# A change to a kernel

A Trainium2 kernel in raw Bass. Each change is traced through the code before it is run; then its result is given, and at the end why.

## The inputs

From the reference program:

~~~python
kernel_name = 'mk_sandwich_d2_jaxref_r8_17ba9d'
~~~

The reference program's inputs, by name, type and shape:

~~~text
L0_attn_x: float32 [8, 512, 128]
L0_attn_Wq: float32 [128, 128]
L0_attn_Wk: float32 [128, 128]
L0_attn_Wv: float32 [128, 128]
L0_attn_Wu: float32 [128, 128]
L0_attn_bu: float32 [128]
L0_ffn_router_ln_scale: float32 [128]
L0_ffn_router_ln_bias: float32 [128]
L0_ffn_router_w: float32 [8, 128]
L0_ffn_router_b: float32 [8]
L0_ffn_expert_ln_scale: float32 [8, 128]
L0_ffn_expert_ln_bias: float32 [8, 128]
L0_ffn_w1: float32 [8, 512, 128]
L0_ffn_b1: float32 [8, 512]
L0_ffn_w2: float32 [8, 128, 512]
L0_ffn_b2: float32 [8, 128]
L1_attn_W_q: float32 [128, 128]
L1_attn_W_k: float32 [32, 128]
L1_attn_W_v: float32 [32, 128]
L1_attn_W_o: float32 [128, 128]
L1_ffn_W_r: float32 [128, 128]
L1_ffn_W_k: float32 [128, 128]
L1_ffn_W_v: float32 [128, 128]
L1_ffn_mu_r: float32 [128]
L1_ffn_mu_k: float32 [128]
~~~

## The kernel

This version passes the check below. Parts that the changes do not touch are left out, as marked.

~~~python
from contextlib import ExitStack
import numpy as np
import concourse.bass as bass
from concourse import mybir
F32 = mybir.dt.float32
BF16 = mybir.dt.bfloat16
F32R = mybir.dt.float32r
ALU = mybir.AluOpType
ACT = mybir.ActivationFunctionType
AX = mybir.AxisListType
NB = 8
T = 512
D = 128
NT = T // 128
NH = 16
HD = D // NH
HG = 4
NG = NH // HG
UNITS = NG * NT
# ... lines 20 to 29 left out
WCOLS = [("wq1", D), ("wk1", D), ("wv1", D), ("wu1", D), ("wq2", D), ("wk2", NG * HD), ("wv2", NG * HD),
# ... lines 31 to 33 left out
WAT, WN = {}, 0
for _name, _n in WCOLS:
    WAT[_name] = (WN, WN + _n)
    WN += _n
RCOLS = [("bu", D), ("router_b", NE), ("order", NE)]
RAT, RN = {}, 0
# ... lines 40 to 59 stand in the diff
def stages(b):
    s = set()
# ... lines 62 to 73 stand in the diff
    n += sum(1 for s in range(FIRST_STEP, b_int) for u in MISC if MISC[u][1] in stages(s))
    return (b - b_int) * len(MISC) + n if not isinstance(b, int) else n
def run_steps(eng, first, unit, after=None):
    def step(b, bi):
        for u in range(UNITS):
            unit(b, bi, u)
    for b in range(first, FULL[0]):
        step(b, b)
    with eng.Fori(FULL[0], FULL[1], 2) as i:
        step(i, FULL[0])
        step(i + 1, FULL[0] + 1)
    for b in range(FULL[1], LAST_STEP + 1):
        for u in range(UNITS):
# ... lines 87 to 91 left out
def build(nc, x_in, weights, rows, w1, w2, rope, fill, out):
    with ExitStack() as ctx:
# ... lines 94 to 134 left out
        MX = sb("MX", [128, 2, NG, NT, HG])
# ... lines 136 to 176 left out
        def rstd_of(pool, slot, eps, stats, ready, chain, base):
            pool.wait_ge(stats, ready)
            pool.tensor_tensor(ve[:, slot, :], mv[:, slot, :, 1], eps[:, :].to_broadcast([128, NT]),
                               ALU.add).then_inc(chain, 1)
# ... lines 181 to 222 left out
        def attention(tag, causal, kv_heads, wq, wk, wv, wo, bias, q_scale, k_scale, roped, fills, clears):
            S = {n: sem(f"{tag}_{n}") for n in (
                "pre_stats", "pre_rstd", "pre_ln", "y_ready", "post_stats", "post_rstd", "post_ln", "xr_ready", "misc_full", "misc_free", "split", "q_scratch", "k_scratch",
                "a_full", "a_free", "m_chain", "m_split", "b_full", "p_ready", "pv_done",
                "ot_ready", "rl_ready", "x_done", "rope_chain")}
            qk_loaded = [sem(f"{tag}_qk_loaded{g}") for g in range(NG)]
            m_loaded = [sem(f"{tag}_m_loaded{g}") for g in range(NG)]
# ... lines 230 to 239 left out
            def misc_evict(eng, b, bi, u):
                eng.wait_ge(S["misc_full"], misc_count(b, bi, u))
            def split(eng, b, bi, k):
                n = KROWS if k else D
                src = QS[0:n, k, :]
                eng.wait_ge(S["misc_free"], misc_count(b, bi, UNIT_OF["k" if k else "q"]))
                if not (isinstance(b, int) and b == FIRST_STEP):
                    eng.wait_ge(S["k_scratch" if k else "q_scratch"], (b + 2) * 16 * SPLITS)
                base = (b + 2) * 8 + k * 4
                cnt = [0]
                def link(ins):
                    cnt[0] += 1
                    ins.then_inc(S["split"], 1)
                    eng.wait_ge(S["split"], base + cnt[0])
                link(eng.tensor_tensor(SPL[0:n, k, 0, :], src, zero[0:n, :].to_broadcast([n, T]), ALU.add))
                link(eng.tensor_tensor(RES[0:n, :], src, SPL[0:n, k, 0, :], ALU.subtract))
                link(eng.tensor_tensor(SPL[0:n, k, 1, :], RES[0:n, :], zero[0:n, :].to_broadcast([n, T]), ALU.add))
                link(eng.tensor_tensor(SPL[0:n, k, 2, :], RES[0:n, :], SPL[0:n, k, 1, :], ALU.subtract))
            def tensor(pe):
                def misc(b, bi, u):
                    item = MISC[u][0]
                    n = misc_count(b, bi, u)
                    if not (isinstance(n, int) and n == 1):
                        pe.wait_ge(S["misc_free"], n - 1)
                    if item == "xT":
# ... lines 265 to 267 left out
                    elif item in ("q", "k"):
                        wt, n_out = (wq, D) if item == "q" else (wk, KROWS)
                        m = pe.matmul(PM[0:n_out, :], w(wt), XNT[:, bi % 2, :], start=True, stop=True)
                    elif item == "v":
                        for i in range(NT):
                            m = pe.matmul(PM[:, i * 128:i * 128 + KROWS], XNT[:, (bi + 1) % 2, i * 128:(i + 1) * 128],
# ... lines 274 to 280 stand in the diff
                                             MS[:, g % 2, i, :, :].rearrange("p c h -> p (c h)"), ident_b[:, :])
                    elif item[0:2] == "oT":
                        g = int(item[2])
                        ob = b - 1 if g == NG - 1 else b
                        pe.wait_ge(S["ot_ready"], ob * NG + g + 1)
                        for i in range(NT):
                            m = pe.transpose(PM[:, i * 128:(i + 1) * 128], OT[:, i * 128:(i + 1) * 128], ident)
                    elif item == "xoT":
# ... lines 289 to 294 left out
                    m.then_inc(S["misc_full"], 1)
                def values(b, bi, u):
                    g, t = divmod(u, NT)
                    pe.wait_ge(S["p_ready"], (b * UNITS + u + 1) * 2)
                    if t == 0 and not (isinstance(b, int) and b == 0 and g == 0):
                        pe.wait_ge(S["ot_ready"], b * NG + g)
# ... lines 301 to 305 left out
                def score_t(b, bi, u, half):
                    g, t = divmod(u, NT)
                    n = b * UNITS * 2 + u * 2 + half
                    if half == 0 and t == 0:
                        pe.wait_ge(m_loaded[g], (b + 1) * 16 * MAX_PARTS)
                    if not (isinstance(b, int) and b == 0 and u == 0):
                        pe.wait_ge(S["p_ready"], n - 1)
                    for j in range(2):
# ... lines 314 to 318 left out
                        if causal:
                            at = j * 512 + q0(t)
                            m = pe.matmul(PB[half][:, at:at + 128], mask_b[:, :], ident_b[:, :],
                                          start=False, stop=True)
                    m.then_inc(S["b_full"], 1)
                def score(b, bi, u, j):
                    g, t = divmod(u, NT)
                    h, i = g * HG + j, NT - 1 - t
                    n = b * UNITS * NT + u * NT + j
                    if isinstance(b, int) and b == 0 and u == 0 and j == 0:
                        pe.wait_ge(filled, fills)
                    if j == 0 and t == 0:
                        pe.wait_ge(qk_loaded[g], (b + 1) * 16 * QK_DMAS)
                    if not (isinstance(b, int) and b == 0 and u == 0 and j < 2):
                        pe.wait_ge(S["a_free"], n - 1)
                    m = pe.matmul(PA[j % 2][:, 0:keys(i)], QO[0:MAX_ROW, bi % 2, h, i * 128:(i + 1) * 128],
                                  KO[0:MAX_ROW, bi % 2, h // share, 0:keys(i)], start=True, stop=True)
# ... lines 336 to 357 stand in the diff
            def scalar(act):
                def evict(b, bi, u):
                    item, stage = MISC[u]
                    if stage not in stages(bi) or item not in ("xT", "q", "k", "v", "xoT"):
                        return
                    misc_evict(act, b, bi, u)
                    if item == "xT":
                        ins = nc.scalar.activation(XNT[:, bi % 2, :], PM[:, :], ACT.Copy)
                    elif item in ("q", "k"):
                        k = int(item == "k")
                        n_out = KROWS if k else D
                        if not (isinstance(b, int) and b == FIRST_STEP):
                            act.wait_ge(S["split"], (b + 1) * 8 + 4 * (k + 1))
                        ins = nc.scalar.activation(QS[0:n_out, k, :], PM[0:n_out, :], ACT.Copy,
                                                   scale=k_scale if k else q_scale)
                    elif item == "v":
                        if isinstance(b, int) and b == -1:
                            act.wait_ge(cleared, clears)
                        ins = nc.scalar.activation(
                            VO[:, (bi + 1) % 2, :, 0:kv_heads, 0:HD],
                            PM[:, :].rearrange("p (i h d) -> p i h d", i=NT, d=HD)[:, :, 0:kv_heads, :], ACT.Copy)
                    else:
                        ins = nc.scalar.activation(XOT[:, :], PM[:, :], ACT.Copy)
                    ins.then_inc(S["misc_free"], 1)
# ... lines 382 to 388 stand in the diff
                    g, t = divmod(u, NT)
                    for half in (0, 1):
                        if "attend" in st:
                            n = b * UNITS * 2 + u * 2 + half
                            act.wait_ge(S["b_full"], n + 1)
                            if half == 0 and not (isinstance(b, int) and b == 0 and u < 4):
                                act.wait_ge(S["pv_done"], b * UNITS + u - 3)
# ... lines 396 to 399 left out
                        if half == 0 and "attend" in st and t == 0 and g > 0:
                            first = isinstance(b, int) and b == 0 and g == 1
                            drain_group(b, bi, g - 1, None if first else
                                        misc_count(b, bi, UNIT_OF["oT3" if g == 1 else f"oT{g - 2}"]))
                        if half == 0 and "finish" in st and u == 0:
                            drain_group(b - 1, bi - 1, NG - 1, misc_count(b, bi, 0))
                    if u in MISC:
                        evict(b, bi, u)
                return unit
            def gpsimd(pool):
                def split_max(b, bi, g, read_before):
                    n = b * NG + g
                    pool.wait_ge(S["a_free"], (n + 1) * HG * NT)
                    if not (isinstance(b, int) and b == 0 and g == 0):
                        pool.wait_ge(S["m_split"], n)
                    if read_before is not None:
                        pool.wait_ge(S["misc_free"], read_before)
                    zeros_m = zero[:, :].unsqueeze(2).to_broadcast([128, NT, HG])
                    mx = MX[:, bi % 2, g, :, :]
                    pool.tensor_tensor(MS[:, g % 2, :, 0, :], zeros_m, mx, ALU.subtract).then_inc(S["m_chain"], 1)
                    pool.tensor_tensor(MR[:, :, :], zeros_m, mx, ALU.subtract).then_inc(S["m_chain"], 1)
                    pool.wait_ge(S["m_chain"], n * 2 + 2)
                    pool.tensor_tensor(MS[:, g % 2, :, 1, :], MR[:, :, :], MS[:, g % 2, :, 0, :],
                                       ALU.subtract).then_inc(S["m_split"], 1)
                def rotate(b, bi):
                    pool.wait_ge(S["pre_ln"], b + 3)
                    if not (isinstance(b, int) and b == FIRST_STEP):
                        pool.wait_ge(S["misc_free"], misc_count(b, bi, 0))
# ... lines 428 to 435 left out
                    pool.tensor_tensor(XR[:, :, 0:H], RT[:, 0], RT[:, 1], ALU.subtract).then_inc(S["rope_chain"], 1)
                    pool.wait_ge(S["rope_chain"], base + 3)
                    pool.tensor_tensor(RT[:, 0], xe, sin, ALU.mult).then_inc(S["rope_chain"], 1)
                    pool.tensor_tensor(RT[:, 1], xo, cos, ALU.mult).then_inc(S["rope_chain"], 1)
                    pool.wait_ge(S["rope_chain"], base + 5)
# ... lines 441 to 464 stand in the diff
                    g, t = divmod(u, NT)
                    i = NT - 1 - t
                    v.wait_ge(S["a_full"], b * UNITS * NT + u * NT + j + 1)
                    mx = MX[:, bi % 2, g, i, j:j + 1]
                    if causal:
                        nc.vector.memset(carry[:, j % 2:j % 2 + 1], 0.0)
                        ins = nc.vector.tensor_tensor_reduce(
                            out=MASKED[:, j % 2, 0:keys(i)], in0=PA[j % 2][:, 0:keys(i)],
                            in1=mask_w[:, T - keys(i):T], scale=1.0, scalar=-3e38, op0=ALU.add, op1=ALU.max,
                            accum_out=mx)
                    else:
                        ins = nc.vector.tensor_reduce(mx, PA[j % 2][:, 0:keys(i)], AX.X, ALU.max)
                    ins.then_inc(S["a_free"], 1)
                def project(b, bi, u, i):
# ... lines 479 to 484 left out
                    if 0 <= k < NT:
                        if k == 0:
                            if not (isinstance(b, int) and b == FIRST_STEP):
                                v.wait_ge(S["xr_ready"] if roped else S["misc_free"],
                                          b + 2 if roped else misc_count(b, bi, 0))
                            v.wait_ge(S["pre_rstd"], (b + 3) * 2)
                        normalise_tile(PRE, src, lambda i: XN[:, i, :], S["pre_ln"], k)
                def divide(b, bi, ob, g, part):
                    o = PM[:, :].rearrange("p (i h c) -> p i h c", i=NT, h=HG)
                    if part == 0:
                        nc.vector.reciprocal(RL[:, :, :], o[:, :, :, HD]).then_inc(S["rl_ready"], 1)
                    else:
                        v.wait_ge(S["rl_ready"], ob * NG + g + 1)
                        nc.vector.tensor_tensor(
                            XO[:, :, g * HG * HD:(g + 1) * HG * HD].rearrange("p i (h d) -> p i h d", d=HD),
                            o[:, :, :, 0:HD], RL[:, :, :].unsqueeze(3).to_broadcast([128, NT, HG, HD]),
                            ALU.mult).then_inc(S["misc_free"], 1)
                def read_item(b, bi, u, part):
                    item, stage = MISC[u]
                    if stage not in stages(bi):
                        return
                    if item[0:2] == "oT":
                        g = int(item[2])
                        if part == 0:
                            v.wait_ge(S["misc_full"], misc_count(b, bi, u))
                        divide(b, bi, b - 1 if g == NG - 1 else b, g, part)
# ... lines 511 to 517 stand in the diff
                    elif item == "out" and part == 0:
                        v.wait_ge(S["misc_full"], misc_count(b, bi, u))
                        pm = PM[:, :].rearrange("p (i d) -> p i d", i=NT)
                        if bias:
                            ins = nc.vector.tensor_tensor(
                                Y[:, :, :], pm, row(bias).unsqueeze(1).to_broadcast([128, NT, D]), ALU.add)
                        else:
                            ins = nc.vector.tensor_copy(Y[:, :, :], pm)
                        ins.then_inc(S["misc_free"], 1)
                def finish(b, bi, u, i):
                    y = lambda i: Y[:, i, :]
                    out_u = UNIT_OF["out"] + 1
                    k = (u - out_u) * NT + i
                    if 2 <= k < 2 + NT:
                        if k == 2:
                            v.wait_ge(S["misc_free"], misc_count(b, bi, UNIT_OF["out"]))
# ... lines 534 to 562 stand in the diff
                    sp.wait_ge(S["split"], (b + 2) * 8 + 4 * (k + 1))
                    heads = kv_heads if k else NH
                    for s in range(SPLITS):
                        dst = scratch["k" if k else "q"][bi % 2, s * HD:(s + 1) * HD, 0:heads * T]
                        sp.dma_start(dst.rearrange("d (h t) -> h d t", h=heads),
                                     SPL[0:heads * HD, k, s, :]).then_inc(S["k_scratch" if k else "q_scratch"], 16)
                def load_group(b, bi, g):
                    sp.wait_ge(S["q_scratch"], (b + 3) * 16 * SPLITS)
                    sp.wait_ge(S["k_scratch"], (b + 3) * 16 * SPLITS)
                    if "attend" in stages(bi):
                        sp.wait_ge(S["b_full"], (b * UNITS + (g + 1) * NT) * 2)
                    sk, sq = scratch["k"][bi % 2], scratch["q"][bi % 2]
                    n = SPLITS * HD
                    kc = slice(g * kg * T, (g + 1) * kg * T)
                    qc = slice(g * HG * T, (g + 1) * HG * T)
                    kd = KO[:, bi % 2].rearrange("p h t -> p (h t)")
                    qd = QO[:, bi % 2].rearrange("p h t -> p (h t)")
                    for s in range(SPLITS):
                        sp.dma_start(kd[n * s:n * (s + 1), kc], sk[:, kc]).then_inc(qk_loaded[g], 16)
                        cut = s * HD
                        sp.dma_start(qd[n * s:n * (s + 1) - cut, qc], sq[cut:n, qc]).then_inc(qk_loaded[g], 16)
                        if s:
                            sp.dma_start(qd[n * (s + 1) - cut:n * (s + 1), qc], sq[0:cut, qc]).then_inc(qk_loaded[g], 16)
                def load_max(mb, mbi, g, item):
                    sp.wait_ge(S["misc_free"], item)
                    for c in range(MAX_PARTS):
                        sp.dma_start(QO[MAX_ROW + c:MAX_ROW + c + 1, mbi % 2, g * HG:(g + 1) * HG, :],
# ... lines 590 to 614 stand in the diff
            "a1", False, NH, "wq1", "wk1", "wv1", "wu1", "bu", 128.0 ** -0.25, 128.0 ** -0.25, False, FILLED, CLEARED)
        TB = NB * NT
        def cols(at, shape, dt=F32):
            n = int(np.prod(shape))
            names = "abc"[:len(shape)]
            ap = arena[:, at:at + n]
# ... lines 621 to 624 left out
        def at(name, shape, offset, dt=F32R):
            return nc.alloc_sbuf_tensor_at(name, shape, dt, offset=offset)
        OPERAND = 2 * NH * T
        ZT = at("ZT", [128, NB * T], ops_at, F32)
        W1H = at("W1H", [128, NE * HID], ops_at + 2 * OPERAND)
        W2H = at("W2H", [128, NE * HID], ops_at + OPERAND)
        W1L, W2L = at("W1L", [128, NE * HID], w_at), at("W2L", [128, NE * HID], w_at + 4 * NE * HID)
# ... lines 632 to 645 left out
        def route_vector(v, s):
            if has_work(s, 4):
                b = s - 4
                v.wait_ge(r_lg_ps, b + 1)
                nc.vector.tensor_tensor(
                    LG[:, b * NT:(b + 1) * NT, :], PA[b % 2][:, 0:NT * NE].rearrange("p (t e) -> p t e", e=NE),
                    row("router_b").unsqueeze(1).to_broadcast([128, NT, NE]), ALU.add).then_inc(r_lg, 1)
# ... lines 653 to 675 left out
        def route_tensor(pe, s):
            if has_work(s, 3):
                b = s - 3
                pe.wait_ge(r_zr, b + 1)
                for i in range(NT):
                    m = pe.matmul(PA[b % 2][:, i * NE:(i + 1) * NE], ZRB[b % 2][:, i * 128:(i + 1) * 128],
                                  w("router_w"), start=True, stop=True)
                m.then_inc(r_lg_ps, 1)
            if has_work(s, 2):
                b = s - 2
                pe.wait_ge(r_ln2, b + 1)
                if b >= 2:
                    pe.wait_ge(r_lg, b - 1)
                for i in range(NT):
                    m = pe.transpose(PA[b % 2][:, i * 128:(i + 1) * 128], XR[:, i, :], ident)
                m.then_inc(r_zt_ps, 1)
        def route_scalar(act, s):
            if has_work(s, 2):
                b = s - 2
                act.wait_ge(r_zt_ps, b + 1)
                nc.scalar.activation(ZT[:, b * T:(b + 1) * T], PA[b % 2][:, :], ACT.Copy).then_inc(r_zt, 1)
                if b >= 2:
                    act.wait_ge(r_lg_ps, b - 1)
                nc.scalar.activation(ZRB[b % 2], PA[b % 2][:, :], ACT.Identity, bias=w("router_t"),
                                     scale=w("router_s")).then_inc(r_zr, 1)
# ... lines 701 to 707 left out
        def gates(v):
# ... lines 709 to 719 left out
            link(nc.vector.tensor_reduce(TOP, LG, AX.X, ALU.add))
# ... lines 721 to 729 left out
            link(nc.vector.scalar_tensor_tensor(out=REST, in0=SEL, scalar=-2.0, in1=LG, op0=ALU.mult, op1=ALU.add))
            highest(REST, TOP2, SEL2)
            link(nc.vector.tensor_tensor(SEL, SEL, SEL2, ALU.add))
            link(nc.vector.tensor_tensor(GT, SEL, LG, ALU.mult))
            link(nc.vector.tensor_tensor(TOP, TOP, TOP2, ALU.add))
            link(nc.vector.reciprocal(TOP, TOP))
            nc.vector.tensor_tensor(GT, GT, over_e(TOP), ALU.mult).then_inc(r_gates, 1)
            v.wait_ge(g_ps, 1)
            nc.vector.tensor_copy(GSB, PA[0][:, 0:256]).then_inc(g_sb, 1)
        with nc.Block() as block:
            @block.tensor
            def _(pe):
                pe.wait_ge(loaded_w, 16)
                pe.wait_ge(consts, CONSTS)
                def after(b, u):
                    if (b, u - 1) in ROUTE_AT:
                        route_tensor(pe, ROUTE_AT[b, u - 1])
                run_steps(pe, FIRST_STEP, tensor1(pe), after)
                for s in range(len(ROUTE_AT), ROUTE_STEPS):
                    route_tensor(pe, s)
                pe.wait_ge(r_gates, 1)
                for k in range(2):
                    m = pe.transpose(PA[0][:, k * 128:(k + 1) * 128],
                                     RT_FLAT[:, TB * NE + k * 128:TB * NE + (k + 1) * 128], ident)
                m.then_inc(g_ps, 1)
            @block.scalar
            def _(act):
                def after(b, u):
                    if (b, u - 2) in ROUTE_AT:
                        route_scalar(act, ROUTE_AT[b, u - 2])
                    if (b, u) == (NB - 1, 0):
                        act.wait_ge(loaded_mw, 32)
                    if (b, u) in W1_HIGH_AT:
                        weights_high(W1_HIGH_AT[b, u], W1, W1H)
                    if (b, u) in W2_HIGH_AT:
                        weights_high(W2_HIGH_AT[b, u], W2, W2H)
                run_steps(act, FIRST_STEP, scalar1(act), after)
                for s in range(len(ROUTE_AT), ROUTE_STEPS):
                    route_scalar(act, s)
                act.wait_ge(r_soft, 2)
                nc.scalar.activation(LG, LG, ACT.Exp).then_inc(r_exp, 1)
            @block.gpsimd
# ... lines 772 to 778 stand in the diff
                        route_gpsimd(pool, ROUTE_AT[b, u])
                    if (b, u) in W1_LOW_AT:
                        k = W1_LOW_AT[b, u]
                        weights_low(pool, k, W1, W1H, W1L, k + 1)
                run_steps(pool, FIRST_STEP + 1, unit, after)
                for k, s in enumerate(range(len(ROUTE_AT), ROUTE_STEPS)):
# ... lines 785 to 789 left out
            def _(v):
# ... lines 791 to 793 left out
                for u in range(4):
                    unit(FIRST_STEP, FIRST_STEP, u)
                clear_values(v, 0)
                for k in (0, 1):
                    split1(v, FIRST_STEP, FIRST_STEP, k)
                v.wait_ge(loaded_x, 16)
                v.wait_ge(loaded_tables, TABLES)
                def after(b, u):
                    if (b, u) in ROUTE_AT:
                        route_vector(v, ROUTE_AT[b, u])
                run_steps(v, FIRST_STEP + 1, unit, after)
                for s in range(len(ROUTE_AT), ROUTE_STEPS):
# ... lines 806 to 808 left out
            def _(sp):
                load_inputs(sp)
                unit = sync1(sp)
                for b in (FIRST_STEP, FIRST_STEP + 1):
                    for u in range(UNITS):
# ... lines 814 to 816 left out
                run_steps(sp, FIRST_STEP + 2, unit)
# ... lines 818 to 823 left out
        HH, HL = at("HH", [128, 2, HB, T], ops_at + 3 * OPERAND), at("HL", [128, 2, HB, T], arena_at)
        ZH, ZL = at("ZH", [128, 2, T], vo_at), at("ZL", [128, 2, T], vo_at + 8 * T)
        G = at("G", [128, 2, T], vo_at + 16 * T, F32)
        ZF = at("ZF", [128, T], vo_at + 24 * T, F32)
        AT = at("AT", [128, T], vo_at + 28 * T, F32)
# ... lines 829 to 836 left out
        def unless_first(b, cond=True):
            return not (isinstance(b, int) and b == 0) and cond
        S2, tensor2, scalar2, gpsimd2, vector2, sync2, _ = attention(
            "a2", True, NG, "wq2", "wk2", "wv2", "wo2", None, HD ** -0.5, 1.0, True, 2 * FILLED, 2 * CLEARED)
        def beside(unit, e):
            for u in BESIDE[e]:
                unit(FIRST_STEP, FIRST_STEP, u)
        with nc.Block() as block:
            def per_batch(eng, body):
                body(0)
                with eng.Fori(1, NB) as b:
                    body(b)
            @block.vector
            def _(v):
                def tokens(b, e):
# ... lines 852 to 854 left out
                    nc.vector.tensor_scalar(ZF[:, :], ZT[:, bass.ds(b * T, T)], w("expert_s")[:, e:e + 1],
                                            w("expert_t")[:, e:e + 1], ALU.mult, ALU.add).then_inc(e_zf, 1)
                def leftovers(b, e, k):
                    n = b * NE + e
                    if k == 0 and not (isinstance(n, int) and n < 2):
# ... lines 860 to 863 left out
                def gather(b, e):
# ... lines 865 to 872 left out
                    nc.vector.scalar_tensor_tensor(out=dst, in0=PV2[e % 2][:, :], scalar=w("b2")[:, e:e + 1],
                                                   in1=G[:, e % 2, :], op0=ALU.add, op1=ALU.mult).then_inc(e_yg, 1)
                    if e:
                        v.wait_ge(e_yg, n + 1)
                        nc.vector.tensor_tensor(AT[:, :], AT[:, :], YG, ALU.add).then_inc(e_acc, 1)
                def finish(b):
# ... lines 879 to 882 left out
                def add(b):
                    normalise(v, POST, lambda i: Y[:, i, :], lambda i: Y[:, i, :], e_rstd, (b + 1) * 2, e_ln)
                    v.wait_ge(e_ln, b + 1)
                    xb = X[:, bass.ds(b * T, T)]
                    nc.vector.tensor_tensor(xb, xb, Y[:, :, :].rearrange("p i d -> p (i d)"),
                                            ALU.add).then_inc(e_x, 1)
                def body(b, last=False):
                    for e in range(NE):
                        for k in range(HB):
# ... lines 892 to 901 left out
                            if k == 2 and e == 1 and unless_first(b):
                                finish(b - 1)
                            if k == 2 and e == 3 and unless_first(b):
                                add(b - 1)
# ... lines 906 to 917 left out
                finish(NB - 1)
                add(NB - 1)
                v.wait_ge(e_x, NB)
            @block.gpsimd
            def _(pool):
                def split_tokens(b, e):
                    n = b * NE + e
                    pool.wait_ge(e_zf, n + 1)
                    if not (isinstance(n, int) and n < 2):
                        pool.wait_ge(e_h_ps, (n - 1) * HB)
                    pool.tensor_tensor(ZH[:, e % 2, :], ZF[:, :], zero[:, :].to_broadcast([128, T]),
                                       ALU.add).then_inc(e_zh, 1)
# ... lines 930 to 951 left out
            def _(pe):
# ... lines 953 to 966 left out
                def output(b, e):
                    n = b * NE + e
                    if not (isinstance(n, int) and n < 2):
# ... lines 970 to 1003 left out
                pe.wait_ge(S2["misc_free"], misc_count(FIRST_STEP, FIRST_STEP, UNIT_OF["k"]))
                back(NB - 1)
            @block.scalar
            def _(act):
                def body(b, last=False):
                    for e in range(NE):
                        n = b * NE + e
                        for k in range(HB):
# ... lines 1012 to 1016 left out
                            if k == 0 and not (isinstance(n, int) and n < 2):
# ... lines 1018 to 1028 left out
            def _(sp):
                def body(b):
                    for e in range(NE):
                        n = b * NE + e
                        if not (isinstance(n, int) and n < 2):
                            sp.wait_ge(e_yg, n - 1)
# ... lines 1035 to 1041 stand in the diff
        SG = F[:, 6 * T:8 * T].rearrange("p (c t) -> p c t", c=2)
        YO = F[:, 8 * T:10 * T].rearrange("p (c i d) -> p c i d", c=2, i=NT)
        PR = F[:, 10 * T:12 * T].rearrange("p (k t) -> p k t", k=2)
        XS = F[:, 12 * T:13 * T + 2]
        f_const, f_stats, f_rstd, f_ln, f_xs_ps, f_xs, f_mix, f_k_ps, f_r_ps, f_k, f_k2, f_out_ps, f_sig, f_gated = (
            sem(n) for n in ("f_const", "f_stats", "f_rstd", "f_ln", "f_xs_ps", "f_xs", "f_mix", "f_k_ps", "f_r_ps",
# ... lines 1048 to 1050 left out
        def beside_attention(s):
            return s < len(MIX_AT)
# ... lines 1053 to 1056 left out
        def mix_constants(v):
            nc.vector.memset(XS[:, 0:2], 0.0).then_inc(f_const, 1)
            for k, name in enumerate(("mu_r", "mu_k")):
                nc.vector.tensor_scalar(MU[:, k:k + 1], w(name), -1.0, 1.0, ALU.mult, ALU.add).then_inc(f_const, 1)
        def mix_vector(v, s, part):
            if has_work(s, 4) and part == 0:
# ... lines 1063 to 1065 left out
            if has_work(s, 3) and part == 0:
# ... lines 1067 to 1077 left out
            if has_work(s, 1) and part == 0:
# ... lines 1079 to 1082 left out
            if has_work(s, 2) and part == 0:
# ... lines 1084 to 1087 left out
            if has_work(s, 1) and part == 1:
# ... lines 1089 to 1091 left out
                for k, name in enumerate(("mu_r", "mu_k")):
                    v.wait_ge(f_prev, b * 2 + k + 1)
                    nc.vector.scalar_tensor_tensor(
                        out=XM[:, b % 2, k, :], in0=XS[:, 2:T + 2], scalar=w(name), in1=PR[:, k, :],
                        op0=ALU.mult, op1=ALU.add).then_inc(f_mix, 1)
            if has_work(s, 0) and part == 1:
# ... lines 1098 to 1101 left out
        def mix_gpsimd(pool, s):
            if has_work(s, 4):
# ... lines 1104 to 1106 left out
                pool.tensor_tensor(xb, xb, YO[:, b % 2, :, :].rearrange("p i d -> p (i d)"), ALU.add).then_inc(f_x, 1)
# ... lines 1108 to 1112 left out
        def mix_tensor(pe, s, part):
            if has_work(s, 2) and part == 0:
# ... lines 1115 to 1125 left out
            if has_work(s, 1) and part == 1:
# ... lines 1127 to 1135 left out
            if has_work(s, 2) and part == 2:
# ... lines 1137 to 1146 left out
        def mix_scalar(act, s, part):
            if has_work(s, 2) and part == 0:
# ... lines 1149 to 1157 left out
            if has_work(s, 1) and part == 1:
                b = s - 1
                act.wait_ge(f_xs_ps, b + 1)
                act.wait_ge(*((f_mix, b * 2) if b else (f_const, 3)))
                nc.scalar.activation(XS[:, 2:T + 2], xs_bank(b)[:, :], ACT.Copy).then_inc(f_xs, 1)
                act.wait_ge(f_xs, b + 1)
                for k in range(2):
                    nc.scalar.activation(PR[:, k, :], XS[:, 1:T + 1], ACT.Identity,
                                         scale=MU[:, k:k + 1]).then_inc(f_prev, 1)
        def interleave(eng, mix, parts, offsets):
            def after(b, u):
                for part, offset in zip(parts, offsets):
                    at = (b, u - offset) if u >= offset else (b - 1, u - offset + UNITS)
                    if at in MIX_AT:
                        mix(eng, MIX_AT[at], part)
            return after
        def rest(eng, mix, parts):
            for s in range(len(MIX_AT), MIX_STEPS):
                for part in parts:
                    mix(eng, s, part)
        with nc.Block() as block:
            @block.tensor
            def _(pe):
                run_steps(pe, FIRST_STEP + 1, tensor2(pe), interleave(pe, mix_tensor, (0, 1, 2), (0, 1, 2)))
                rest(pe, mix_tensor, (0, 1, 2))
            @block.scalar
            def _(act):
                run_steps(act, FIRST_STEP + 1, scalar2(act), interleave(act, mix_scalar, (0, 1), (0, 1)))
                rest(act, mix_scalar, (0, 1))
            @block.gpsimd
            def _(pool):
                step = lambda pool, s, part: mix_gpsimd(pool, s)
                run_steps(pool, FIRST_STEP + 1, gpsimd2(pool), interleave(pool, step, (0,), (0,)))
                rest(pool, step, (0,))
            @block.vector
            def _(v):
# ... lines 1194 to 1202 left out
                run_steps(v, FIRST_STEP + 1, vector2(v), after)
                rest(v, mix_vector, (0, 1))
            @block.sync
            def _(sp):
                fill_operands(sp)
                unit = sync2(sp)
                unit(FIRST_STEP, FIRST_STEP, UNITS - 1)
                run_steps(sp, FIRST_STEP + 1, unit)
# ... lines 1211 to 1255 left out
~~~

## The check

Each version is built for the chip and then run in the instruction-level simulator with its race detector on. The run must end, and the outputs must be finite and agree with the reference within bounds. A version can fail by a data race, a semaphore race, a deadlock, NaN or inf, wrong values, a read of memory that it has not written, or a refusal by the build. The simulator fills memory that was never written with NaN and refuses most reads of bytes that still belong to an earlier tile.

## Change 1, to the kernel above

~~~diff
--- before.py
+++ after.py
@@ -40,20 +40,21 @@
 for _name, _n in RCOLS:
     RAT[_name] = (RN, RN + _n)
     RN += _n
-ROUTE_AT = {**{(NB - 1, 2 * s + 1): s for s in range(6)}, (NB, 5): 6}
+ROUTE_AT = {(NB - 1, 2): 0, (NB - 1, 6): 1, (NB - 1, 9): 2, (NB - 1, 11): 3, (NB - 1, 13): 4, (NB - 1, 15): 5,
+            (NB, 5): 6}
 ROUTE_STEPS = NB + 4
-MIX_AT = {(NB - 1, 1): 0, (NB - 1, 4): 1, (NB - 1, 8): 2, (NB - 1, 11): 3, (NB - 1, 15): 4, (NB, 5): 5}
+MIX_AT = {(NB - 1, 2): 0, (NB - 1, 7): 1, (NB - 1, 11): 2, (NB - 1, 15): 3, (NB, 5): 4}
 MIX_STEPS = NB + 4
 PIECES = 4
 PIECE = NE * HID // PIECES
 W1_HIGH_AT = {(NB - 1, 2 + 3 * k): k for k in range(PIECES)}
 W1_LOW_AT = {(NB - 1, 4 + 3 * k): k for k in range(PIECES)}
 W2_HIGH_AT = {(NB, 8 + k): k for k in range(PIECES)}
-BESIDE = {0: (0, 1), 1: (2, 3), 2: (4, 5), 3: (6,), 4: (7,), 5: (8,), 6: (9,), 7: ()}
-MISC = {2: ("oT3", "finish"), 3: ("xoT", "finish"), 4: ("xT", "project"), 5: ("oT0", "attend"),
-        6: ("q", "project"), 7: ("k", "project"), 8: ("m3", "attend"), 9: ("out", "finish"),
-        10: ("oT1", "attend"), 11: ("v", "score"), 12: ("m0", "score"), 13: ("m1", "score"),
-        14: ("m2", "score"), 15: ("oT2", "attend")}
+BESIDE = {0: (0, 1), 1: (2, 3), 2: (4, 5), 3: (6, 7, 8), 4: (9, 10), 5: (11,), 6: (), 7: ()}
+MISC = {1: ("m1", "attend"), 2: ("oT3", "finish"), 3: ("xoT", "finish"), 4: ("xT", "project"), 5: ("m2", "attend"),
+        6: ("out", "finish"), 7: ("oT0", "attend"), 8: ("q", "project"), 9: ("m3", "attend"), 10: ("k", "project"),
+        11: ("oT1", "attend"), 12: ("v", "prepare"), 13: ("m0", "prepare"), 14: ("oT2", "attend")}
+LEAD = 8
 UNIT_OF = {item: u for u, (item, _) in MISC.items()}
 FIRST_STEP, LAST_STEP = -2, NB
 FULL = (1, NB - 3)
@@ -62,12 +63,17 @@
     if b + 2 < NB:
         s.add("project")
     if 0 <= b + 1 < NB:
-        s.add("score")
+        s.add("prepare")
     if 0 <= b < NB:
         s.add("attend")
     if 0 <= b - 1:
         s.add("finish")
     return s
+def score_unit(b, b_int, u):
+    ahead = u >= UNITS - LEAD
+    if not 0 <= b_int + ahead < NB:
+        return None
+    return b + ahead, b_int + ahead, (u + LEAD) % UNITS
 def misc_count(b, b_int, unit):
     st = stages(b_int)
     n = sum(1 for u in MISC if u <= unit and MISC[u][1] in st)
@@ -274,7 +280,7 @@
                                           w(wv), start=True, stop=True)
                     elif item[0] == "m":
                         g = int(item[1])
-                        mb = b if item == "m3" else b + 1
+                        mb = b + 1 if item == "m0" else b
                         pe.wait_ge(S["m_split"], mb * NG + g + 1)
                         for i in range(NT):
                             m = pe.transpose(PMb[0:MAX_PARTS * HG, i * 128:(i + 1) * 128],
@@ -336,22 +342,23 @@
                     m.then_inc(S["a_full"], 1)
                 def unit(b, bi, u):
                     st = stages(bi)
-                    if "score" in st:
-                        score(b + 1, bi + 1, u, 0)
+                    ahead = score_unit(b, bi, u)
+                    if ahead:
+                        score(*ahead, 0)
                     if "attend" in st:
                         score_t(b, bi, u, 0)
-                    if "score" in st:
-                        score(b + 1, bi + 1, u, 1)
+                    if ahead:
+                        score(*ahead, 1)
                     if "attend" in st and u > 0:
                         values(b, bi, u - 1)
                     if "finish" in st and u == 0:
                         values(b - 1, bi - 1, UNITS - 1)
-                    if "score" in st:
-                        score(b + 1, bi + 1, u, 2)
+                    if ahead:
+                        score(*ahead, 2)
                     if "attend" in st:
                         score_t(b, bi, u, 1)
-                    if "score" in st:
-                        score(b + 1, bi + 1, u, 3)
+                    if ahead:
+                        score(*ahead, 3)
                     if u in MISC and MISC[u][1] in st:
                         misc(b, bi, u)
                 return unit
@@ -382,7 +389,7 @@
                 def drain_group(b, bi, g, before_it):
                     act.wait_ge(S["pv_done"], b * UNITS + (g + 1) * NT)
                     if before_it is not None:
-                        act.wait_ge(S["misc_free"], before_it)
+                        act.wait_ge(S["misc_full"], before_it)
                     nc.scalar.activation(OT[:, :], PV[:, :], ACT.Copy).then_inc(S["ot_ready"], 1)
                 def unit(b, bi, u):
                     st = stages(bi)
@@ -441,24 +448,24 @@
                     pool.tensor_tensor(XR[:, :, H:D], RT[:, 0], RT[:, 1], ALU.add).then_inc(S["xr_ready"], 1)
                 def unit(b, bi, u):
                     st = stages(bi)
-                    if u == 0 and "project" in st:
+                    if u == 0 and "attend" in st:
+                        first = isinstance(b, int) and b == 0
+                        split_max(b, bi, 1, None if first else misc_count(b, bi, 0))
+                    if u == 1 and "project" in st:
                         rstd_of(pool, PRE, eps5, S["pre_stats"], (b + 3) * 2, S["pre_rstd"], (b + 2) * 2)
                     if u == 2 and "project" in st and roped:
                         rotate(b, bi)
-                    if u == 1 and "attend" in st:
-                        split_max(b, bi, NG - 1, misc_count(b, bi, 0))
-                    if u == 5 and "score" in st:
-                        early = isinstance(b, int) and b == -1
-                        split_max(b + 1, bi + 1, 0, None if early else misc_count(b, bi, 0))
-                    if u == 10 and "score" in st:
-                        early = isinstance(b, int) and b == -1
-                        split_max(b + 1, bi + 1, 1, None if early else misc_count(b, bi, UNIT_OF["m3"]))
-                    if u == 13 and "score" in st:
-                        split_max(b + 1, bi + 1, 2, misc_count(b, bi, UNIT_OF["m0"]))
-                    if u in (7, 8) and "project" in st:
-                        split(pool, b, bi, int(u == 8))
-                    if u == 11 and "finish" in st:
+                    if u == 4 and "attend" in st:
+                        split_max(b, bi, 2, misc_count(b, bi, 0))
+                    if u == 8 and "attend" in st:
+                        split_max(b, bi, 3, misc_count(b, bi, UNIT_OF["m1"]))
+                    if u == 8 and "finish" in st:
                         rstd_of(pool, POST, eps5, S["post_stats"], b * 2, S["post_rstd"], (b - 1) * 2)
+                    if u in (9, 11) and "project" in st:
+                        split(pool, b, bi, int(u == 11))
+                    if u == 12 and "prepare" in st:
+                        first = isinstance(b, int) and b == -1
+                        split_max(b + 1, bi + 1, 0, None if first else misc_count(b, bi, UNIT_OF["m2"]))
                 return unit
             def vector(v):
                 def maximum(b, bi, u, j):
@@ -511,7 +518,7 @@
                     elif item[0] == "m" and part == 0:
                         v.wait_ge(S["misc_full"], misc_count(b, bi, u))
                         g = int(item[1])
-                        mb = b if item == "m3" else b + 1
+                        mb = b + 1 if item == "m0" else b
                         if not (isinstance(mb, int) and mb == 0 and g < 2):
                             v.wait_ge(m_loaded[(g + 2) % NG], (mb + 1 if g >= 2 else mb) * 16 * MAX_PARTS)
                         nc.vector.tensor_copy(MT[:, g % 2, :], PMb[0:MAX_PARTS * HG, 0:T]).then_inc(S["misc_free"], 1)
@@ -534,29 +541,27 @@
                         stats_tile(POST, y, S["post_stats"], k - 2)
                     if k == 3 + NT:
                         aggregate(v, POST, S["post_stats"], (b - 1) * 2)
-                    if u == 13:
+                    if u == 10:
                         if i == 0:
                             v.wait_ge(S["post_rstd"], b * 2)
                         normalise_tile(POST, y, y, S["post_ln"], i)
-                    if u == 14 and i == 0:
+                    if u == 11 and i == 0:
                         v.wait_ge(S["post_ln"], b)
                         xb = X[:, bass.ds((b - 1) * T, T)]
                         nc.vector.tensor_tensor(xb, xb, Y[:, :, :].rearrange("p i d -> p (i d)"),
                                                 ALU.add).then_inc(S["x_done"], 1)
                 def unit(b, bi, u):
                     st = stages(bi)
+                    ahead = score_unit(b, bi, u)
                     for i in range(NT):
-                        if "score" in st:
-                            maximum(b + 1, bi + 1, u, i)
+                        if ahead:
+                            maximum(*ahead, i)
                         if "project" in st:
                             project(b, bi, u, i)
                         if u - 1 in MISC and i < 2:
                             read_item(b, bi, u - 1, i)
                         if "finish" in st:
                             finish(b, bi, u, i)
-                    if u == UNITS - 1:
-                        for part in (0, 1):
-                            read_item(b, bi, u, part)
                 return unit
             def sync(sp):
                 def to_scratch(b, bi, k):
@@ -590,25 +595,19 @@
                                      MT[c * HG:(c + 1) * HG, g % 2, :]).then_inc(m_loaded[g], 16)
                 def unit(b, bi, u):
                     st = stages(bi)
-                    if u == UNIT_OF["m3"] and "attend" in st:
-                        load_max(b, bi, NG - 1, misc_count(b, bi, UNIT_OF["m3"]))
-                    if u == UNIT_OF["out"] and "project" in st:
+                    if u in (UNIT_OF["m1"], UNIT_OF["m2"], UNIT_OF["m3"]) and "attend" in st:
+                        load_max(b, bi, int(MISC[u][0][1]), misc_count(b, bi, u))
+                    if u == UNIT_OF["m1"] and bi != FIRST_STEP and "project" in stages(bi - 1):
+                        load_group(b - 1, bi - 1, 2)
+                        load_group(b - 1, bi - 1, 3)
+                    if u == UNIT_OF["v"] and "project" in st:
                         to_scratch(b, bi, 0)
                         to_scratch(b, bi, 1)
-                    if u != UNITS - 1:
-                        return
-                    if "project" in st:
+                    if u == UNITS - 1 and "prepare" in st:
+                        load_max(b + 1, bi + 1, 0, misc_count(b, bi, UNIT_OF["m0"]))
+                    if u == UNITS - 1 and "project" in st:
                         load_group(b, bi, 0)
-                    if "score" in st:
-                        load_max(b + 1, bi + 1, 0, misc_count(b, bi, UNIT_OF["m0"]))
-                        load_max(b + 1, bi + 1, 1, misc_count(b, bi, UNIT_OF["m1"]))
-                    if "project" in st:
                         load_group(b, bi, 1)
-                    if "score" in st:
-                        load_max(b + 1, bi + 1, 2, misc_count(b, bi, UNIT_OF["m2"]))
-                    if "project" in st:
-                        load_group(b, bi, 2)
-                        load_group(b, bi, 3)
                 return unit
             return S, tensor, scalar, gpsimd, vector, sync, split
         S1, tensor1, scalar1, gpsimd1, vector1, sync1, split1 = attention(
@@ -772,7 +771,7 @@
             def _(pool):
                 make_constants(pool)
                 unit = gpsimd1(pool)
-                for u in range(UNIT_OF["k"]):
+                for u in range(4):
                     unit(FIRST_STEP, FIRST_STEP, u)
                 def after(b, u):
                     if (b, u) in ROUTE_AT:
@@ -1035,7 +1034,7 @@
                         sp.dma_start(G[:, e % 2, :], gates_dram[e, bass.ds(b * T, T)].partition_broadcast(128)
                                      ).then_inc(e_g[e % 2], 16)
                 per_batch(sp, body)
-                sync2(sp)(FIRST_STEP, FIRST_STEP, UNIT_OF["out"])
+                sync2(sp)(FIRST_STEP, FIRST_STEP, UNIT_OF["v"])
         F = at("F", [128, 2 * NE * HID], w_at, F32)
         XM = F[:, 0:4 * T].rearrange("p (c k t) -> p c k t", c=2, k=2)
         KA = F[:, 4 * T:6 * T].rearrange("p (c t) -> p c t", c=2)
~~~

### Trace

1. Hunks in order.
- `ROUTE_AT`: seven slots, the sixth at `(NB - 1, 15)`. `MIX_AT`: five entries instead of six. `BESIDE` and `MISC` renumbered; `LEAD = 8` added.
- `stages`: "score" becomes "prepare". New `score_unit` moves scoring eight units later.
- PE `misc`: `mb` is `b + 1` for m0 only. PE `unit`: scores go through `ahead` (`PA`, `a_full`, `a_free`).
- `drain_group`: waits `misc_full` instead of `misc_free` before writing `OT`.
- Pool `unit`: new units for `rstd_of`, `split_max`, `split` (`MS`, `MR`, `SPL`).
- Vector: `mb` in the `MT` copy, post-norm at 10 and 11, the extra read at unit 15 removed.
- Sync: `load_max` and `load_group` redistributed; groups 2 and 3 load one step later.
- First-step pool loop is `range(4)`; the MoE block's sync call uses `UNIT_OF["v"]`.

2. Scoring schedule. `score_unit` gives None for step -2 and for units 0 to 7 of step -1. Step -1 units 8 to 15 score batch 0 units 0 to 7; step 0 units 0 to 7 score batch 0 units 8 to 15. Step 7 scores only in units 0 to 7. The count `n = b*64 + u*4 + j` stays consecutive, and PE and Vector use the same function, so `a_full` and `a_free` stay paired.

3. Do the maxima arrive in time? At pool u=0, `split_max(b, bi, 1)` waits `a_free >= 64b+32`, reached at the end of step b-1. Group 2 at u=4 waits 64b+48 (scored by unit 3), group 3 at u=8 waits 64b+64 (unit 7), and group 0 of b+1 at u=12 waits 64(b+1)+16 (unit 11). PE takes m1, m2, m3, m0 at units 1, 5, 9, 13. `score_t` needs groups 1, 2, 3 at units 4, 8, 12 and group 0 at the next unit 0. No cycle appears here.

4. Slots of `MS` and `MT`. `MS` slot 1 takes m1 then m3: group 3 waits `misc_count(b, bi, UNIT_OF["m1"])`, and the next m1 waits the whole prior step. Slot 0 takes m0 then m2, then m0 again behind `UNIT_OF["m2"]`. `MT` reuse waits `m_loaded[(g + 2) % NG]`: m2 of batch b waits group 0 of b (sync unit 15 of the previous step), and m0 of b+1 waits group 2 of b (sync unit 5). Each is issued earlier on sync.

5. `OT` with `misc_full`. The transposes that read `OT` increment `misc_full` on completion, so a drain after that count overwrites nothing unread. Group 0 drains at u=4 after oT3 (unit 2), group 1 at u=8 after oT0 (unit 7), group 2 at u=12 after oT1 (unit 11), group 3 at the next u=0 after everything, oT2 at 14 included. The weaker wait suffices.

6. Operand loads. Step s unit 15 loads groups 0 and 1 of batch s+2, first scored at step s+1 unit 8. Groups 2 and 3 load at step s+1 unit 1, first scored at step s+2 unit 0. Is the scratch overwritten too early? The same parity is rewritten at step s+2 unit 12 after `split`, which follows PE's q at unit 8; PE had waited on `qk_loaded[2]` and `qk_loaded[3]` at units 0 and 4. Ordered. The guard `bi != FIRST_STEP` stops a false load at step -2.

7. Post-norm: out at 6, copied to `Y` by Vector in unit 7, stats at k=2..5, aggregate at k=7 (u=8, i=3), pool `rstd_of` at u=8, normalise at 10, add at 11. `MISC` has no unit 15, so the removed trailing read served nothing.

8. `BESIDE` for step -2: q at e=3 and k at e=4 for PE and ScalarE, splits at 9 (e=4) and 11 (e=5). All project work is covered.

9. `MIX_AT` ends step 7 at `(7, 15)`. `interleave` handles offsets by `(b - 1, u - offset + UNITS)`, so offset 1 fires at `after(8, 0)` and offset 2 at `after(8, 1)`. No step is lost there.

10. Does `ROUTE_AT` wrap too? Its callbacks do not use `interleave`. Tensor tests `if (b, u - 1) in ROUTE_AT`, and ScalarE tests `if (b, u - 2) in ROUTE_AT`. For `(7, 15): 5`, PE would need u=16 and ScalarE u=17, while the loop is `for u in range(UNITS)` with UNITS = 16. At `(8, 0)` PE looks up `(8, -1)`, which is no key. The old keys ended at `(7, 11)`, reached at u=12 and u=13. The old and new `(8, 5)` are reached at u=6 and u=7. The new `(7, 13)` is reached at 14 and 15. So only s=5 vanishes, on PE and on ScalarE.

11. Is s=5 caught afterwards? The remainder loop is `range(len(ROUTE_AT), ROUTE_STEPS)`; the length is 7, so it starts at 7. It is not caught. Vector and Pool test `(b, u)` directly and do run s=5.

12. Counts by hand, with `b = s - 3` and `b = s - 2` in `route_tensor`. PE s=2: r_zt_ps=1. s=3: r_lg_ps=1, r_zt_ps=2. s=4: r_lg_ps=2, r_zt_ps=3. s=5 absent. ScalarE s=2, 3, 4 give r_zr=1, 2, 3.

13. Next trip, s=6. PE at `after(8, 6)` takes the `has_work(s, 3)` branch first: b=3, `pe.wait_ge(r_zr, b + 1)` wants 4, value 3. ScalarE at `after(8, 7)`: b=4, `act.wait_ge(r_zt_ps, b + 1)` wants 5, value 3. Vector at `after(8, 5)`: b=2, `v.wait_ge(r_lg_ps, b + 1)` wants 3, value 2. PE would raise r_lg_ps and r_zt_ps only past its own wait, and r_zr rises only past ScalarE's. Nothing else printed increments these. Vector is stuck regardless of timing, and PE and ScalarE wait on each other.

14. Could hidden lines save it? The call site of `after` lies in the omitted lines 87 to 91, but the visible loop bounds u by UNITS. The `has_work` definition is omitted; its uses fix b as s minus the argument.

15. Could a race come earlier, when routing writes `PA` in step 7? PE's first routing write is at `after(7, 10)`, behind m3 at unit 9, whose `m_split` follows all of batch 7's `a_free`. The score reads are finished by then.

16. Weighing: the attention rearrangement closes on the printed lines. The lost routing step 5 holds on every schedule, and the stall comes before any output can be compared. The forecast is a hang in step 8 of the first attention block.

Verdict before the run: it deadlocks (chance of passing: 4 in 100).

### Result

The version failed with a semaphore race.

~~~text
SemaphoreRace: SP (I-6672) increments semaphore 137:a1_qk_loaded3 from 128 to 144 and is not ordered after PE (I-232)'s wait for it >= 128, which can be met by SP (I-6616) (incremented it to 16), SP (I-6617) (incremented it to 32), SP (I-6618) (incremented it to 48), SP (I-6619) (incremented it to 64), SP (I-6620) (incremented it to 80), SP (I-6621) (incremented it to 96), SP (I-6622) (incremented it to 112), SP (I-6623) (incremented it to 128) and also by SP (I-6617) (incremented it to 32), SP (I-6618) (incremented it to 48), SP (I-6619) (incremented it to 64), SP (I-6620) (incremented it to 80), SP (I-6621) (incremented it to 96), SP (I-6622) (incremented it to 112), SP (I-6623) (incremented it to 128) and this update: on hardware the wait may pass after either.
~~~

## Trying a fix

SP's update of a1_qk_loaded3 from 128 to 144 is batch 1's first group 3 load; PE's wait for 128 is batch 0's. `load_group` sends eight increments of 16. Change 1 issues batch 1's load at step 0 unit 1, but PE's `score` waits for batch 0's only at unit 4. SP's waits on scratch and m1 order it after neither that wait nor the eight earlier increments. Every later step repeats this. The added line `load_group(b - 1, bi - 1, 3)` under m1 is the fault. Group 3 must follow PE's unit 4; m2's `load_max` supplies that at unit 5. Group 2, waited at unit 0, is ordered by m1; groups 0 and 1 by m0. Separately, steps 10 to 13 find routing step 5 unreachable, so its key moves to `(NB, 1)`.

~~~diff
--- before.py
+++ after.py
@@ -41,5 +41,5 @@
     RAT[_name] = (RN, RN + _n)
     RN += _n
-ROUTE_AT = {(NB - 1, 2): 0, (NB - 1, 6): 1, (NB - 1, 9): 2, (NB - 1, 11): 3, (NB - 1, 13): 4, (NB - 1, 15): 5,
+ROUTE_AT = {(NB - 1, 2): 0, (NB - 1, 6): 1, (NB - 1, 9): 2, (NB - 1, 11): 3, (NB - 1, 13): 4, (NB, 1): 5,
             (NB, 5): 6}
 ROUTE_STEPS = NB + 4
@@ -600,4 +600,5 @@
                     if u == UNIT_OF["m1"] and bi != FIRST_STEP and "project" in stages(bi - 1):
                         load_group(b - 1, bi - 1, 2)
+                    if u == UNIT_OF["m2"] and bi != FIRST_STEP and "project" in stages(bi - 1):
                         load_group(b - 1, bi - 1, 3)
                     if u == UNIT_OF["v"] and "project" in st:
~~~

The m2 `misc_free` count follows PE's unit 5 transpose, hence its unit 4 wait, so batch s+1's group 3 increments come after batch s's wait. The load still precedes its first score at step s+1 unit 4 and the scratch rewrite at unit 12. Routing step 5 now reaches PE at `(8, 2)` and ScalarE at `(8, 3)`, before step 6. Left-out routing and mixing waits may hide another fault, which is the main risk. Chance of passing: 80 in 100.

The patched version passed the check.

The pass confirms that both edits together satisfy the check; neither was run alone, and the patched version was not run on a chip. The patch cures both faults. It gives up issuing group 3's load at unit 1 and running routing step 5 in step 7. A wait in `load_group`, and lookups that wrap as `interleave` does, are other places to mend. "Every later step repeats this": only steps 1 to 6 do; steps 7 and 8 issue no group 3 `load_group`.

## Why change 1 failed

The deciding rule is the message's: an increment that a wait did not count must be ordered after that wait, or after the increments it counted. The Trainium skill's DMA page agrees: DMAs in flight that share a semaphore let a later one's engine increments fill an earlier count. About a step of other work separates the two loads, and this version was not run on a chip.

The starting kernel loaded group 3 at unit 15, after `load_max(b + 1, bi + 1, 2, ...)`; m2's PE work in unit 14 follows the wait at unit 12.

The trace in hindsight. Step 6 went wrong. It asked only "Is the scratch overwritten too early?" and closed with "Ordered." It took safe scratch and alternating parity as enough, and never asked what orders the next batch's increments of the same semaphore after the previous batch's wait. Nor does `b_full` help one step later: it is then awaited only to 32, batch 0's `score_t` work, which leaves batch 1's wait uncovered.

Steps 10 to 13 recount correctly. That hang was not run, since the race stops the version first; the key `(NB, 1)` removes it in the patched version. Step 16's "the attention rearrangement closes on the printed lines" is false for the reason given for step 6, and it ranked a fault of step 8 first only because the earlier one was missed.

To carry over. When a change moves a DMA load earlier than, or its consumer's wait later than, before, check for each shared completion semaphore that the next batch's first increment is ordered after the previous batch's wait, or after the increments which that wait counts; separate buffers give neither.
